# A change to a kernel

A Trainium2 kernel in raw Bass. Each change is traced through the code before it is run; then its result is given, and at the end why.

## The inputs

From the reference program:

~~~python
kernel_name = 'mk_gnn_resnorm_d4_gnn_r16_01fff4'
~~~

The reference program's inputs, by name, type and shape:

~~~text
x: float32 [6250, 128]
src: int32 [100000]
dst: int32 [100000]
edge_attr_3: float32 [100000, 3]
edge_weight: float32 [100000]
L0_gnn_W_att_w: float32 [128, 128]
L0_gnn_W_att_b: float32 [128]
L0_gnn_W1_w: float32 [128, 128]
L0_gnn_W1_b: float32 [128]
L0_gnn_W2_w: float32 [128, 128]
L0_gnn_W2_b: float32 [128]
L0_gnn_a: float32 [256, 1]
L1_gnn_Wq: float32 [128, 128]
L1_gnn_Wk: float32 [128, 128]
L1_gnn_Wv: float32 [128, 128]
L1_gnn_We: float32 [3, 4]
L1_gnn_Wo: float32 [128, 128]
L1_gnn_bo: float32 [128]
L1_gnn_Wm: float32 [256, 128]
L1_gnn_bm: float32 [128]
L2_gnn_We1: float32 [256, 64]
L2_gnn_be1: float32 [64]
L2_gnn_We2: float32 [64, 64]
L2_gnn_be2: float32 [64]
L2_gnn_Wn1: float32 [192, 128]
L2_gnn_bn1: float32 [128]
L2_gnn_Wn2: float32 [128, 128]
L2_gnn_bn2: float32 [128]
L3_gnn_W1: float32 [128, 128]
L3_gnn_b1: float32 [128]
L3_gnn_W2: float32 [128, 128]
L3_gnn_b2: float32 [128]
~~~

## The kernel

This version passes the check below. Parts that the changes do not touch are left out, as marked.

~~~python
import concourse.bass as bass
from concourse import mybir
from contextlib import ExitStack
F32 = mybir.dt.float32
BF16 = mybir.dt.bfloat16
I32 = mybir.dt.int32
U32 = mybir.dt.uint32
ALU = mybir.AluOpType
ACT = mybir.ActivationFunctionType
AX = mybir.AxisListType
P = 128
D = 128
N, E = 6250, 100000
ET = -(-E // P)
BT = 4
NT = -(-N // (P * BT)) * BT
NB = NT // BT
NP = NT * P
G = 4
RING = 4
USED = -(-N // P)
STEPS = -(-(ET + USED - 1) // (G * RING)) * G * RING
GROUPS = STEPS // G
ITERS = GROUPS // RING
SB = -(-STEPS // P)
COLS = SB * P
CG = 8
CRING = 12
CSLOTS = CG * CRING
# ... lines 30 to 33 left out
AW = 132
H, HD = 4, 32
EH = 64
PAD_DST = 1 << 20
SORT = 8 * P
SORT_TILES = SORT
KEY_TOP = 1 << 30
KEY_BITS = 13
KEY_PAD = 511.75
SCALE = float(HD) ** -0.5
EPS = 1e-5
BIG = 1e30
class Chain:
    def __init__(self, eng, sem, base=0):
        self.eng, self.sem, self.base, self.n = eng, sem, base, 0
    def __call__(self, instruction):
        self.n += 1
        return instruction.then_inc(self.sem, 1)
    def wait(self):
        self.eng.wait_ge(self.sem, self.base + self.n)
# ... lines 54 to 63 left out
def build(nc, x, edge_i, edge_f, W_att_w, W_att_b, W1_w, W1_b, W2_w, W2_b, a_vec,
# ... lines 65 to 67 left out
    with ctx:
        def sb(name, shape, dt=F32):
            return ctx.enter_context(nc.sbuf_tensor(name, shape, dt))
        early, early_sems = ExitStack(), []
        def sem(name, early_only=True):
            if early_only and early_sems is not None:
                early_sems.append(early.enter_context(nc.semaphore(name)))
                return early_sems[-1]
# ... lines 76 to 82 stand in the diff
        t4 = dram("table_gcn2", [NP, D])
        sorted_dram = dram("sorted_dram", [SORT_TILES, P])
        step2_slot_dram = nc.dram_tensor("step2_slot_dram", [COLS], I32, kind="Internal").ap()
        step2_node_dram = nc.dram_tensor("step2_node_dram", [COLS], I32, kind="Internal").ap()
# ... lines 87 to 94 left out
        ring = arena[:, NT * 3 * D // 2:NT * 3 * D // 2 + RING * G * 2 * D].rearrange("p (s d) -> p s d", s=RING * G)
        conv_ring = arena[:, 0:CSLOTS * D]
        ROW2 = 3 * EH // 2
        at = [CSLOTS * ROW2]
        mlp_ring = arena[:, 0:at[0]].bitcast(BF16)
        def arena_rows(words, rows=P):
# ... lines 101 to 106 left out
        dst_score = look[:, 0:NT, :].rearrange("p t c -> p (t c)").bitcast(F32)[:, 0:NP]
        dis = sb("dis", [P, NT])
        neg_max = sb("neg_max", [P, NT + G - 1])
# ... lines 110 to 116 stand in the diff
        ew_now = sb("ew_now", [P, RING * CG])
        bias_now = sb("bias_now", [P, RING, G * H])
        hot = sb("hot", [P, RING, G, P], BF16)
        hotf = sb("hotf", [P, RING, G, P])
        hotT = sb("hotT", [P, RING, G * P], BF16)
        wide = sb("wide", [P, RING, G, AW])
        lg = sb("lg", [P, RING, 2, G * H])
        small = sb("small", [P, RING, 8 * G])
        junk = sb("junk", [P, 2, G * D])
        put_i = sb("put_i", [P, RING, G], I32)
        iota_i = sb("iota_i", [P, P], I32)
        iota = sb("iota", [P, P])
        iota_b = sb("iota_b", [P, P], BF16)
        ident = sb("ident", [P, P])
        ident_b = sb("ident_b", [P, P], BF16)
# ... lines 132 to 137 stand in the diff
        eps = sb("eps", [P, 1])
        w_in = sb("w_in", [P, 3, D])
# ... lines 140 to 164 left out
        ringf = ring[:, :, :].rearrange("p a b -> p (a b)")
        tA, tB, tC, tX, tN, tY = (ringf[:, n * BT * D:(n + 1) * BT * D].rearrange("p (t d) -> p t d", t=BT) for n in range(6))
        tT0 = ringf[:, 6 * BT * D:6 * BT * D + BT * AW].rearrange("p (t c) -> p t c", t=BT)
# ... lines 168 to 174 left out
        last_i = key[0:1, 0:ET].bitcast(I32)
        tabf = tab[:, :, :].rearrange("p t c -> p (t c)")
# ... lines 177 to 191 left out
        rel2 = tabf[:, keep:keep + COLS]
        dst2_t = tabf[:, keep + COLS:keep + 2 * COLS].bitcast(I32)
        pair = [ctx.enter_context(nc.psum_tensor(f"pair{n}", [P, 1024], F32)) for n in range(4)]
# ... lines 195 to 202 stand in the diff
        zeros2 = wide[0:1, :, :, :].rearrange("p a b c -> p (a b c)")[:, P + 2 * CG * EH:2 * P + 3 * CG * EH].bitcast(BF16)[:, 0:512]
        hot8 = hotf[:, :, :, :].rearrange("p a b c -> p (a b c)").rearrange("p (k u e) -> p k u e", k=2, u=CG)
# ... lines 205 to 207 left out
        slot_i = sb("slot_i", [P, SB], I32)
        rounds = sem("gather_rounds", False)
        gathered = [sem(f"gathered{g}", False) for g in range(RING)]
        conv_gathered = [sem(f"conv_gathered{g}", False) for g in range(CRING)]
        conv_count = [0] * CRING
        slots_out = sem("slots_out", False)
        gcount = [0]
        v, s_, t_, q_ = nc.vector, nc.scalar, nc.tensor, nc.gpsimd
        loaded_dst, loaded_w, loaded_x = sem("loaded_dst"), sem("loaded_w"), sem("loaded_x")
        iota_made, const_made = sem("iota_made"), sem("const_made")
        prep_v = sem("prep_vector")
        node_out, steps_got, keys_done, tiles_done = sem("node_out"), sem("steps_got"), sem("keys_done"), sem("tiles_done")
# ... lines 220 to 225 stand in the diff
        with nc.Block() as block:
            @block.sync
            def _(sp):
                with nc.allow_non_contiguous_dma(reason="last dst of each tile, columns of biases"):
                    sp.dma_start(last_i[:, :], edge_i[:, 2 * P - 1:2 * P].rearrange("t one -> one t")).then_inc(loaded_dst, 16)
# ... lines 231 to 263 left out
                    sp.dma_start(xs[:, :, :], x.rearrange("(t p) d -> p t d", p=P)).then_inc(loaded_x, 16)
                    sp.wait_ge(rows_cleared, 1)
# ... lines 266 to 271 stand in the diff
                    sp.dma_start(step_node[:, :], step_node_dram.rearrange("(one s) -> one s", one=1)).then_inc(node_in, 16)
                    sp.wait_ge(slots_done, 1)
                    sp.dma_start(step_slot_dram.rearrange("(b p) -> p b", p=P), slot_i[:, :]).then_inc(slots_out, 16)
                sp.wait_ge(loaded_x, 16)
# ... lines 276 to 288 stand in the diff
                for b in range(SB):
                    at = bass.IndirectOffsetOnAxis(ap=put_i[:, :, :].rearrange("p a b -> p (a b)")[:, b:b + 1].bitcast(U32), axis=0)
                    q_.indirect_dma_start(got_i[:, b, :], None, edge_i, at).then_inc(steps_got, 16)
                    q_.indirect_dma_start(got_f[:, b, :], None, edge_f, at).then_inc(steps_got, 16)
# ... lines 293 to 295 left out
            def _(dve):
                ch = Chain(dve, prep_v)
                v.memset(tile_rows[:, :, 0, :], 0)
                v.memset(tile_rows[:, :, 1, :], PAD_DST).then_inc(rows_cleared, 1)
# ... lines 300 to 336 left out
                v.tensor_copy(slot_i[:, :], slot).then_inc(slots_done, 1)
                dve.wait_ge(loaded_tiles, 16 * SB)
                v.tensor_copy(tile_rows_f.rearrange("p (b r) -> p b r", b=SB), tile_rows[:, :, 0, :]).then_inc(tiles_ready, 1)
# ... lines 340 to 342 left out
                v.tensor_copy(part_i[:, :], small[:, 0, 0:SB]).then_inc(tiles_done, 1)
                ch(v.tensor_scalar(out=small[:, 3, 0:SB], in0=small[:, 2, 0:SB], scalar1=float(P), scalar2=None, op0=ALU.mult))
# ... lines 345 to 350 stand in the diff
                for b in range(SB):
# ... lines 352 to 354 left out
                for b in range(SB):
                    at = slice(b * P, (b + 1) * P)
# ... lines 357 to 413 left out
        def tiles(b):
            return bass.ds(b * BT, BT)
# ... lines 416 to 419 left out
        def place(k, g, placed, *columns):
            for now, every in columns + ((idx_now, src_i),):
                last = s_.copy(now[:, g * G:(g + 1) * G], every[:, bass.ds(k * G, G)])
            last.then_inc(placed, 1)
# ... lines 424 to 456 left out
        def normalize(ch, b, y, outs, std):
# ... lines 458 to 460 left out
            for u in range(BT):
                last = v.tensor_scalar(out=outs[u], in0=y[:, u, :], scalar1=mv[:, u, 0:1], scalar2=stat[:, u, 6:7],
                                       op0=ALU.subtract, op1=ALU.mult)
            return last
# ... lines 465 to 670 stand in the diff
        assert SHARE * NB <= COLS
        with nc.Block() as block:
            @block.gpsimd
            def _(pool):
                pool.sem_inc(x_T, 1)
                with pool.Fori(0, NB) as b:
                    pool.wait_ge(x_T, b + 1)
                    pool.sem_inc(rounds, 1)
                    q_.tensor_copy(tX[:, :, :], xs[:, tiles(b), :]).then_inc(x_staged, 1)
# ... lines 680 to 694 left out
            def _(act):
                with act.Fori(0, NB) as b:
                    act.wait_ge(x_T, b + 2)
                    s_.copy(rT[:, 0, :], bank[0][:, :]).then_inc(xT_kept, 1)
                    act.wait_ge(score_mm, b + 1)
                    s_.activation(dst_score[:, bass.ds(b * BT * P, BT * P)], bank[3][:, :], ACT.Identity, bias=wad[:, 1:2])
# ... lines 701 to 725 left out
            def _(sp):
# ... lines 727 to 776 stand in the diff
                    nodes = nodes_of(dve, regs, g)
                    dve.wait_ge(l0_placed, k + 1)
# ... lines 779 to 794 left out
                    v.scalar_tensor_tensor(out=lg[:, g, 1, 0:G], in0=lg[:, g, 0, 0:G], scalar=0.01, in1=lg[:, g, 0, 0:G],
                                           op0=ALU.mult, op1=ALU.max).then_inc(l0_logit, 1)
                def back(i, g):
                    k = i * RING + g
                    nodes = nodes_of(dve, regs, g)
                    def add(u):
                        here = flat(acc[:, bass.ds(nodes[u], 1), 0:D + 2])
                        if u:
                            dve.wait_ge(l0_acc[u - 1], k + 1)
                        else:
                            dve.wait_ge(l0_sum, k + 1)
                            dve.wait_ge(l0_acc[G - 1], k + 2)
# ... lines 807 to 823 stand in the diff
             "hn", "c", "mixed", "prod", "prodT", "prodT_kept", "mm", "xn", "xnT", "xnT_kept", "kv_mm", "q_mm", "kv_kept", "q0",
# ... lines 825 to 991 left out
            def _(pool):
                with pool.Fori(0, ITERS) as i:
                    for g in range(RING):
                        gather(pool, i * RING + g, g, t1, 2 * D, l1_placed, t1_out)
# ... lines 996 to 1050 left out
                def turn(i, g):
                    pe.wait_ge(l1_hot, i * RING + g + 1)
                    for u in range(G):
                        last = t_.transpose(TR[:, :].bitcast(BF16)[:, u * P:(u + 1) * P], hot[:, g, u, :], ident_b[:, :])
                    last.then_inc(l1_hotT, 1)
# ... lines 1056 to 1164 left out
            def _(sp):
                for used in early_sems[0::4]:
                    sp.sem_clear(used)
            @block.scalar
            def _(act):
                for used in early_sems[1::4]:
                    act.sem_clear(used)
            @block.vector
            def _(dve):
                for used in early_sems[2::4]:
                    dve.sem_clear(used)
            @block.tensor
            def _(pe):
                for used in early_sems[3::4]:
                    pe.sem_clear(used)
# ... lines 1180 to 1421 left out
                def turn(k, g):
                    pe.wait_ge(l2_hot, k + 1)
                    at_least(pe, l2_hot_kept, k, 0)
                    for u in range(CG):
                        last = t_.transpose(TR.bitcast(BF16)[:, u * P:(u + 1) * P], hot_b8[:, g % 2, u, :], ident_b[:, :])
                    last.then_inc(l2_hotT, 1)
# ... lines 1428 to 1676 left out
                    def step(i, g, k):
                        act.wait_ge(summed, k + 1)
                        if not isinstance(k, int) or k + LAG + 1 < CTILE_GROUPS:
                            place_tiles(k + LAG + 1, (g + LAG + 1) % CRING)
                        place_steps(k + RING, g + RING).then_inc(placed, 1)
# ... lines 1682 to 1770 left out
            def _(act):
                with act.Fori(0, NB) as b:
                    act.wait_ge(n4_rT, b + 1)
                    s_.activation(rT[:, 0, :], bank[0][:, :], ACT.Relu, bias=bg1c[:, 0:1]).then_inc(n4_rT_kept, 1)
            @block.gpsimd
            def _(pool):
                pool.wait_ge(n4_own, NB)
                q_.memset(acc_all[:, :, :], 0.0)
            @block.sync
            def _(sp):
                sp.sem_inc(n4_kept, 1)
                with sp.Fori(0, NB) as b:
                    sp.wait_ge(n4_kept, b + 2)
                    sp.dma_start(t4.rearrange("(t p) c -> p t c", p=P)[:, tiles(b), :], tab[:, tiles(b), 0:D]).then_inc(t4_out, 16)
                sp.wait_ge(t4_out, 16 * NB)
# ... lines 1786 to 1811 left out
            def _(act):
                with act.Fori(0, NB) as b:
                    root(act, b, n5_var, n5_std)
# ... lines 1815 to 1827 left out
            def _(sp):
                with sp.Fori(0, NB) as b:
                    sp.wait_ge(n5_done, b + 1)
                    sp.dma_start(out.rearrange("(t p) c -> p t c", p=P)[:, tiles(b), :], tab[:, tiles(b), 0:D]).then_inc(n5_out, 16)
                sp.wait_ge(n5_out, 16 * NB)
# ... lines 1833 to 1857 left out
~~~

## The check

Each version is built for the chip and then run in the instruction-level simulator with its race detector on. The run must end, and the outputs must be finite and agree with the reference within bounds. A version can fail by a data race, a semaphore race, a deadlock, NaN or inf, wrong values, a read of memory that it has not written, or a refusal by the build. The simulator fills memory that was never written with NaN and refuses most reads of bytes that still belong to an earlier tile.

## Change 1, to the kernel above

~~~diff
--- before.py
+++ after.py
@@ -76,7 +76,7 @@
             return ctx.enter_context(nc.semaphore(name))
         def dram(name, shape):
             return nc.dram_tensor(name, shape, F32, kind="Internal").ap()
-        t0 = dram("table_attention", [NP, AW])
+        t0 = dram("table_attention", [NP, 2 * D])
         t1 = dram("table_key_value", [NP, 2 * D])
         t2 = nc.dram_tensor("table_edge_mlp", [NP, 3 * EH], BF16, kind="Internal").ap()
         t3 = dram("table_gcn1", [NP, D])
@@ -110,7 +110,7 @@
         src_i = sb("src_i", [P, COLS], I32)
         rel = sb("rel", [P, COLS])
         ew = sb("ew", [P, COLS])
-        key = sb("key", [P, COLS])
+        key = sb("key", [P, SORT])
         step_node = sb("step_node", [1, COLS], I32)
         idx_now = sb("idx_now", [P, CSLOTS], I32)
         rel_now = sb("rel_now", [P, CSLOTS])
@@ -132,6 +132,8 @@
         part_i = sb("part_i", [P, SB], I32)
         part = sb("part", [P, SB])
         sign = sb("sign", [P, 2])
+        part1 = sb("part1", [P, SB])
+        tiny = sb("tiny", [P, 4, SB])
         sign_i = sb("sign_i", [P, 1], I32)
         pick_last = sb("pick_last", [P, P])
         ones = sb("ones", [P, P])
@@ -195,8 +197,9 @@
         bank = [pair[n // 2][:, (n % 2) * 512:(n % 2 + 1) * 512] for n in range(8)]
         tile_rows = ringf[:, 0:2 * COLS].bitcast(I32).rearrange("p (b e r) -> p b e r", b=SB, e=2)
         tile_rows_f = ringf[:, 2 * COLS:3 * COLS]
-        sort_a = ringf[:, 2 * COLS:2 * COLS + SORT]
-        sort_b = ringf[:, 2 * COLS + SORT:2 * COLS + 2 * SORT]
+        pad_key = tile_rows_f.rearrange("p (b r) -> p b r", b=SB)
+        sort_a = hot[:, :, :, :].rearrange("p a b c -> p (a b c)").bitcast(F32)
+        sort_b = hotT[:, :, :].rearrange("p a b -> p (a b)").bitcast(F32)
         hot_b8 = hot[:, :, :, :].rearrange("p a b c -> p (a b c)").rearrange("p (k u e) -> p k u e", k=2, u=CG)
         hotT8 = hotT[:, :, :].rearrange("p a b -> p (a b)").rearrange("p (k e) -> p k e", k=2)
         s2 = wide[:, :, :, :].rearrange("p a b c -> p (a b c)")[:, P:P + 2 * CG * EH].rearrange("p (k e) -> p k e", k=2)
@@ -220,6 +223,7 @@
         rows_ready, rows_T, rows_kept = sem("rows_ready"), sem("rows_T"), sem("rows_kept")
         w_T, scratch_used, node_in = sem("w_T"), sem("scratch_used"), sem("node_in")
         tile_row_done, keys_T = sem("tile_row_done"), sem("keys_T")
+        sort_v, pick_made, t0_filled = sem("sort_vector"), sem("pick_made"), sem("t0_filled")
         rows_cleared, loaded_tiles, slots_done, tiles_ready, tiles_T = (
             sem("rows_cleared"), sem("loaded_tiles"), sem("slots_done"), sem("tiles_ready"), sem("tiles_T"))
         NW = [0]
@@ -266,6 +270,7 @@
                     for b in range(SB):
                         n = min(P, ET - b * P)
                         sp.dma_start(tile_rows[0:n, b, :, :].rearrange("p e r -> p (e r)"), edge_i[b * P:b * P + n, :]).then_inc(loaded_tiles, 16)
+                    sp.dma_start(t0[:, AW:2 * D], x[:, AW - D:D]).then_inc(t0_filled, 16)
                     sp.wait_ge(tiles_done, 1)
                     sp.dma_start(step_node_dram.rearrange("(b p) -> p b", p=P), part_i[:, :]).then_inc(node_out, 16)
                     sp.wait_ge(node_out, 16)
@@ -276,13 +281,17 @@
                 sp.wait_ge(loaded_w, NW[0])
                 sp.wait_ge(node_in, 16)
                 sp.wait_ge(slots_out, 16)
+                sp.wait_ge(t0_filled, 16)
             @block.gpsimd
             def _(pool):
                 q_.iota(iota_i[:, :], pattern=[[1, P]], base=0, channel_multiplier=0).then_inc(iota_made, 1)
                 q_.iota(part_i[:, :], pattern=[[P, SB]], base=0, channel_multiplier=1).then_inc(iota_made, 1)
                 q_.iota(src_i[0:1, 0:ET], pattern=[[1, ET]], base=0, channel_multiplier=0).then_inc(iota_made, 1)
                 q_.memset(ident[:, :], 0.0).then_inc(iota_made, 1)
-                pool.wait_ge(iota_made, 4)
+                q_.memset(pick_last[:, :], 0.0).then_inc(iota_made, 1)
+                pool.wait_ge(iota_made, 5)
+                q_.affine_select(out=pick_last[:, :], in_=pick_last[:, :], compare_op=ALU.not_equal, fill=1.0,
+                                 base=1 - P, pattern=[[0, P]], channel_multiplier=1).then_inc(pick_made, 1)
                 q_.affine_select(out=ident[:, :], in_=ident[:, :], compare_op=ALU.not_equal, fill=1.0,
                                  base=0, pattern=[[-1, P]], channel_multiplier=1).then_inc(const_made, 1)
                 pool.wait_ge(keys_done, 1)
@@ -345,6 +354,25 @@
                 dve.wait_ge(tiles_T, 1)
                 ch(v.tensor_copy(src_t[:, 0:512], bank[6][:, :]))
                 ch(v.tensor_copy(src_t[:, 512:COLS], bank[7][:, 0:COLS - 512]))
+                keys_i = key[:, 0:COLS].bitcast(I32).rearrange("p (b r) -> p b r", b=SB)
+                ch(v.tensor_scalar(out=keys_i, in0=tile_rows[:, :, 0, :], scalar1=KEY_BITS, scalar2=KEY_TOP,
+                                   op0=ALU.logical_shift_left, op1=ALU.bitwise_or))
+                ch(v.tensor_scalar(out=pad_key, in0=tile_rows[:, :, 1, :], scalar1=float(1 << KEY_BITS), scalar2=KEY_PAD, op0=ALU.is_ge, op1=ALU.mult))
+                ch(v.tensor_copy(sign_i[:, :], part[:, 0:1]))
+                ch(v.memset(key[:, COLS:SORT], KEY_PAD))
+                ch(v.tensor_scalar(out=part1[:, :], in0=part[:, :], scalar1=1.0, scalar2=None, op0=ALU.add))
+                ch.wait()
+                ch(v.tensor_tensor(out=keys_i, in0=keys_i, in1=tile_rows[:, :, 1, :], op=ALU.bitwise_or))
+                ch(v.tensor_scalar(out=sign_i[:, :], in0=sign_i[:, :], scalar1=1, scalar2=None, op0=ALU.bitwise_and))
+                ch.wait()
+                ch(v.tensor_tensor(out=key[:, 0:COLS], in0=key[:, 0:COLS], in1=tile_rows_f, op=ALU.max))
+                ch(v.tensor_copy(sign[:, 1:2], sign_i[:, :]))
+                ch.wait()
+                odd = key[:, :].rearrange("p (m h) -> p m h", h=2)[:, :, 1]
+                ch(v.tensor_scalar(out=odd, in0=odd, scalar1=-1.0, scalar2=None, op0=ALU.mult))
+                ch(v.tensor_scalar(out=sign[:, 0:1], in0=sign[:, 1:2], scalar1=-2.0, scalar2=1.0, op0=ALU.mult, op1=ALU.add))
+                ch.wait()
+                ch(v.tensor_scalar(out=sign[:, 1:2], in0=sign[:, 0:1], scalar1=-1.0, scalar2=None, op0=ALU.mult))
                 dve.wait_ge(steps_got, 32 * SB)
                 ch(v.tensor_copy(got_if, got_i))
                 ch.wait()
@@ -465,206 +493,6 @@
         def root(act, b, var, std):
             act.wait_ge(var, b + 1)
             s_.activation(stat[:, :, 6], mv[:, :, 1], ACT.Sqrt, bias=eps[:, 0:1]).then_inc(std, 1)
-        (sort_v, sort_rows, sort_T, sort_kept, sort_written, sort_last, sort_lastB, sort_steps, sort_got, sort_rel, sort_relT, sort_slots, sort_nodes,
-         sort_out, sort_iota, sort_pick) = (sem(f"sort_{n}") for n in (
-             "vector", "rows", "T", "kept", "written", "last", "last_spread", "steps", "got", "rel", "rel_T", "slots", "nodes", "out", "iota", "pick"))
-        TURNS = 15
-        with nc.Block() as block:
-            tile_iota_i = tabf[:, 0:SORT].bitcast(I32)
-            tile_iota = tabf[:, SORT:2 * SORT]
-            last_tile_i = tabf[:, 2 * SORT:3 * SORT].bitcast(I32)
-            last_tile = ringf[:, 0:SORT]
-            picked = ringf[:, SORT:SORT + COLS].bitcast(I32)
-            turned = []
-            @block.vector
-            def _(dve):
-                ch = Chain(dve, sort_v)
-                now, then = sort_a, sort_b
-                def ordered(a, b, lo, hi, swapped=None):
-                    for out, op in ((lo, ALU.min), (hi, ALU.max)):
-                        if swapped is None:
-                            ch(v.tensor_tensor(out=out, in0=a, in1=b, op=op))
-                        else:
-                            neg, plain = (b, a) if swapped else (a, b)
-                            ch(v.scalar_tensor_tensor(out=out, in0=neg, scalar=-1.0, in1=plain, op0=ALU.mult, op1=op))
-                def merge(source, out, d):
-                    x, y = (t.rearrange("p (m h d) -> p m h d", h=2, d=d) for t in (source, out))
-                    ordered(x[:, :, 0, :], x[:, :, 1, :], y[:, :, 0, :], y[:, :, 1, :])
-                def first_merge(source, out, k, limit):
-                    if 2 * k <= limit:
-                        x, y = (t.rearrange("p (m s h d) -> p m s h d", s=2, h=2, d=k // 2) for t in (source, out))
-                        for s in range(2):
-                            ordered(x[:, :, s, 0, :], x[:, :, s, 1, :], y[:, :, s, 0, :], y[:, :, s, 1, :], swapped=(s == 0))
-                    else:
-                        x, y = (t.rearrange("p (m h d) -> p m h d", h=2, d=k // 2) for t in (source, out))
-                        ordered(x[:, :, 0, :], x[:, :, 1, :], y[:, :, 0, :], y[:, :, 1, :], swapped=True)
-                keys_i = now[:, 0:COLS].bitcast(I32).rearrange("p (b r) -> p b r", b=SB)
-                pads = then[:, 0:COLS].rearrange("p (b r) -> p b r", b=SB)
-                ch(v.tensor_scalar(out=keys_i, in0=tile_rows[:, :, 0, :], scalar1=KEY_BITS, scalar2=KEY_TOP,
-                                   op0=ALU.logical_shift_left, op1=ALU.bitwise_or))
-                ch(v.tensor_scalar(out=pads, in0=tile_rows[:, :, 1, :], scalar1=float(1 << KEY_BITS), scalar2=KEY_PAD, op0=ALU.is_ge, op1=ALU.mult))
-                ch(v.tensor_copy(sign_i[:, :], part[:, 0:1]))
-                ch(v.memset(now[:, COLS:SORT], KEY_PAD))
-                ch.wait()
-                ch(v.tensor_tensor(out=keys_i, in0=keys_i, in1=tile_rows[:, :, 1, :], op=ALU.bitwise_or))
-                ch(v.tensor_scalar(out=sign_i[:, :], in0=sign_i[:, :], scalar1=1, scalar2=None, op0=ALU.bitwise_and))
-                ch.wait()
-                ch(v.tensor_tensor(out=now[:, 0:COLS], in0=now[:, 0:COLS], in1=then[:, 0:COLS], op=ALU.max))
-                ch(v.tensor_copy(sign[:, 1:2], sign_i[:, :]))
-                ch.wait()
-                odd = now.rearrange("p (m h) -> p m h", h=2)[:, :, 1]
-                ch(v.tensor_scalar(out=odd, in0=odd, scalar1=-1.0, scalar2=None, op0=ALU.mult))
-                ch(v.tensor_scalar(out=sign[:, 0:1], in0=sign[:, 1:2], scalar1=-2.0, scalar2=1.0, op0=ALU.mult, op1=ALU.add))
-                ch.wait()
-                ch(v.tensor_scalar(out=sign[:, 1:2], in0=sign[:, 0:1], scalar1=-1.0, scalar2=None, op0=ALU.mult))
-                k = 2
-                while k < SORT:
-                    ch.wait()
-                    first_merge(now, then, k, SORT)
-                    now, then = then, now
-                    d = k // 4
-                    while d:
-                        ch.wait()
-                        merge(now, then, d)
-                        now, then = then, now
-                        d //= 2
-                    k *= 2
-                half = SORT // 2
-                ch.wait()
-                ch(v.tensor_scalar(out=ringf[:, 0:half], in0=now[:, half:SORT], scalar1=sign[:, 1:2], scalar2=None, op0=ALU.mult))
-                ch.wait()
-                for out, op in ((then[:, 0:half], ALU.min), (then[:, half:SORT], ALU.max)):
-                    ch(v.scalar_tensor_tensor(out=out, in0=now[:, 0:half], scalar=sign[:, 0:1], in1=ringf[:, 0:half], op0=ALU.mult, op1=op))
-                now, then = then, now
-                d = half // 2
-                def merges(d):
-                    nonlocal now, then
-                    while d:
-                        ch.wait()
-                        merge(now, then, d)
-                        now, then = then, now
-                        d //= 2
-                def turn():
-                    nonlocal now, then
-                    ch.wait()
-                    turned.append((now, then))
-                    dve.sem_inc(sort_rows, 1)
-                    now, then = then, now
-                    dve.wait_ge(sort_kept, 2 * len(turned))
-                merges(d)
-                k = 2
-                while k <= P:
-                    turn()
-                    first_merge(now, then, k, P)
-                    now, then = then, now
-                    merges(k // 4)
-                    turn()
-                    merge(now, then, half)
-                    now, then = then, now
-                    merges(half // 2)
-                    k *= 2
-                turn()
-                assert len(turned) == TURNS
-                source = now
-                ch(v.tensor_scalar(out=dst2_t.rearrange("q (p b) -> q b p", b=SORT // P),
-                                   in0=source.bitcast(I32).rearrange("q (b p) -> q b p", p=P)[:, :, 0:COLS * P // SORT],
-                                   scalar1=(1 << KEY_BITS) - 1, scalar2=None, op0=ALU.bitwise_and))
-                ch(v.tensor_scalar(out=last_tile_i, in0=source.bitcast(I32), scalar1=KEY_BITS + 7, scalar2=63,
-                                   op0=ALU.logical_shift_right, op1=ALU.bitwise_and))
-                ch.wait()
-                v.tensor_copy(last_tile, last_tile_i).then_inc(sort_last, 1)
-                dve.wait_ge(sort_iota, 1)
-                ch(v.tensor_copy(tile_iota, tile_iota_i))
-                ch.wait()
-                dve.wait_ge(sort_lastB, 1)
-                keys2 = last_tile_i.bitcast(F32)
-                dve.wait_ge(sort_last, 1)
-                ch(v.tensor_add(keys2, tile_iota, pair[1][:, :]))
-                ch.wait()
-                ch(v.memset(tile_iota, 1.0))
-                ch.wait()
-                for b in range(SB):
-                    ch.wait()
-                    ch(v.scalar_tensor_tensor(out=tabf[:, 0:SORT], in0=keys2, scalar=part[:, b:b + 1], in1=tile_iota,
-                                              op0=ALU.is_lt, op1=ALU.mult, accum_out=small[:, 0, b:b + 1]))
-                ch.wait()
-                e, node = small[:, 1, 0:SB], small[:, 2, 0:SB]
-                ch(v.tensor_scalar(out=e, in0=small[:, 0, 0:SB], scalar1=float(ET - 1), scalar2=None, op0=ALU.min))
-                ch.wait()
-                v.tensor_copy(put_i[:, :, :].rearrange("p a b -> p (a b)")[:, 0:SB], e).then_inc(sort_steps, 1)
-                ch(v.tensor_sub(node, part[:, :], e))
-                ch.wait()
-                ch(v.tensor_scalar(out=small[:, 3, 0:SB], in0=node, scalar1=float(P), scalar2=None, op0=ALU.mult))
-                ch(v.tensor_scalar(out=node, in0=node, scalar1=float(NT - 1), scalar2=None, op0=ALU.min))
-                ch.wait()
-                v.tensor_copy(part_i[:, :], node).then_inc(sort_nodes, 1)
-                for m in (8 * CSLOTS, 4 * CSLOTS, 2 * CSLOTS, CSLOTS):
-                    ch(v.tensor_scalar(out=small[:, 3, SB:2 * SB], in0=e, scalar1=float(m), scalar2=float(-m), op0=ALU.is_ge, op1=ALU.mult))
-                    ch.wait()
-                    ch(v.tensor_add(e, e, small[:, 3, SB:2 * SB]))
-                    ch.wait()
-                v.tensor_copy(slot_i[:, :], e).then_inc(sort_slots, 1)
-                dve.wait_ge(sort_got, 16 * SB)
-                ch(v.tensor_scalar(out=picked, in0=picked, scalar1=KEY_BITS, scalar2=(1 << KEY_BITS) - 1,
-                                   op0=ALU.logical_shift_right, op1=ALU.bitwise_and))
-                ch.wait()
-                src2 = tabf[:, 0:COLS]
-                ch(v.tensor_copy(src2, picked))
-                ch.wait()
-                for b in range(SB):
-                    at = slice(b * P, (b + 1) * P)
-                    last = v.tensor_scalar(out=src2[:, at], in0=src2[:, at], scalar1=small[:, 3, b:b + 1], scalar2=None, op0=ALU.subtract)
-                last.then_inc(sort_rel, 1)
-                dve.wait_ge(sort_relT, 1)
-                v.tensor_copy(rel2[:, 0:512], bank[0])
-                ch(v.tensor_copy(rel2[:, 512:COLS], bank[1][:, 0:COLS - 512]))
-                ch.wait()
-            @block.tensor
-            def _(pe):
-                for n, (rows, _) in enumerate(turned):
-                    pe.wait_ge(sort_rows, n + 1)
-                    for b in range(SORT // P):
-                        last = t_.transpose(pair[0][:, b * P:(b + 1) * P], rows[:, b * P:(b + 1) * P], ident[:, :])
-                        if b % 4 == 3:
-                            last.then_inc(sort_T, 1)
-                pe.wait_ge(sort_pick, 1)
-                pe.wait_ge(sort_last, 1)
-                for h in range(2):
-                    last = t_.matmul(bank[2 + h][:, :], pick_last[:, :], last_tile[:, h * 512:(h + 1) * 512], start=True, stop=True)
-                last.then_inc(sort_lastB, 1)
-                pe.wait_ge(sort_rel, 1)
-                for b in range(SB):
-                    last = t_.transpose(bank[b // 4][:, b % 4 * P:(b % 4 + 1) * P], tabf[:, b * P:(b + 1) * P], ident[:, :])
-                last.then_inc(sort_relT, 1)
-            @block.scalar
-            def _(act):
-                for n, (_, columns) in enumerate(turned):
-                    for h in range(2):
-                        act.wait_ge(sort_T, 2 * n + h + 1)
-                        s_.copy(columns[:, h * 512:(h + 1) * 512], bank[h]).then_inc(sort_kept, 1)
-            @block.gpsimd
-            def _(pool):
-                q_.iota(tile_iota_i, pattern=[[1, SORT // P], [SORT // P, P]], base=0, channel_multiplier=0).then_inc(sort_iota, 1)
-                q_.memset(pick_last[:, :], 0.0).then_inc(sort_out, 1)
-                pool.wait_ge(sort_out, 1)
-                q_.affine_select(out=pick_last[:, :], in_=pick_last[:, :], compare_op=ALU.not_equal, fill=1.0,
-                                 base=1 - P, pattern=[[0, P]], channel_multiplier=1).then_inc(sort_pick, 1)
-                pool.wait_ge(sort_steps, 1)
-                pool.wait_ge(sort_written, 16)
-                for b in range(SB):
-                    at = bass.IndirectOffsetOnAxis(ap=put_i[:, :, :].rearrange("p a b -> p (a b)")[:, b:b + 1].bitcast(U32), axis=0)
-                    q_.indirect_dma_start(picked.bitcast(F32)[:, b * P:(b + 1) * P], None, sorted_dram, at).then_inc(sort_got, 16)
-            @block.sync
-            def _(sp):
-                final = turned[-1][0]
-                sp.wait_ge(sort_rows, TURNS)
-                sp.dma_start(sorted_dram.rearrange("(p t) e -> p (t e)", p=P), final).then_inc(sort_written, 16)
-                with nc.allow_non_contiguous_dma(reason="step tables"):
-                    sp.wait_ge(sort_nodes, 1)
-                    sp.dma_start(step2_node_dram.rearrange("(b p) -> p b", p=P), part_i[:, :]).then_inc(sort_out, 16)
-                    sp.wait_ge(sort_slots, 1)
-                    sp.dma_start(step2_slot_dram.rearrange("(b p) -> p b", p=P), slot_i[:, :]).then_inc(sort_out, 16)
-                sp.wait_ge(sort_out, 33)
         x_staged, x_T, xT_kept, t0_mm, t0_kept, score_mm, t0_out, t0_free, n0_v = (
             sem(f"n0_{n}") for n in ("x_staged", "x_T", "xT_kept", "t0_mm", "t0_kept", "score_mm", "t0_out", "t0_free", "vector"))
         SHARE = -(-STEPS // NB)
@@ -727,50 +555,182 @@
                 sp.sem_inc(t0_free, 1)
                 with sp.Fori(0, NB) as b:
                     sp.wait_ge(t0_kept, b + 2)
-                    sp.dma_start(t0.rearrange("(t p) c -> p t c", p=P)[:, tiles(b), :], tT0[:, :, :]).then_inc(t0_out, 16)
+                    sp.dma_start(t0.rearrange("(t p) c -> p t c", p=P)[:, tiles(b), 0:AW], tT0[:, :, :]).then_inc(t0_out, 16)
                     sp.wait_ge(t0_out, 16 * b + 16)
                     sp.sem_inc(t0_free, 1)
         l0_placed, l0_logit, l0_wide, l0_sum, l0_v, l0_p = (
             sem(f"l0_{n}") for n in ("placed", "logit", "wide", "sum", "vector", "prob"))
         l0_acc = [sem(f"l0_acc{u}") for u in range(G)]
+        (sort_rows, sort_T, sort_kept, sort_written, sort_last, sort_lastB, sort_steps, sort_got, sort_rel, sort_relT, sort_slots, sort_nodes,
+         sort_out) = (sem(f"sort_{n}") for n in (
+             "rows", "T", "kept", "written", "last", "last_spread", "steps", "got", "rel", "rel_T", "slots", "nodes", "out"))
+        turned, late = [], {}
+        def unrolled(step):
+            for k in range(GROUPS):
+                step(k // RING, k % RING, min(k, RING), min(GROUPS - 1 - k, RING))
         with nc.Block() as block:
-            @block.gpsimd
-            def _(pool):
-                with pool.Fori(0, ITERS) as i:
-                    for g in range(RING):
-                        gather(pool, i * RING + g, g, t0, AW, l0_placed, t0_out)
-            @block.scalar
-            def _(act):
-                for k in range(RING):
-                    place(k, k, l0_placed, (rel_now, rel), (ew_now, ew))
-                with act.Fori(0, ITERS) as i:
-                    for g in range(RING):
-                        k = i * RING + g
-                        act.wait_ge(l0_logit, k + 1)
-                        s_.activation(small[:, g, 0:G], lg[:, g, 1, 0:G], ACT.Exp).then_inc(l0_p, 1)
-                        s_.copy(wide[:, g, :, D + 1], ew_now[:, g * G:(g + 1) * G])
-                        act.wait_ge(l0_p, k + 1)
-                        for u in range(G):
-                            last = s_.activation(wide[:, g, u, 0:D + 1], ring[:, g * G + u, 0:D + 1], ACT.Identity,
-                                                 scale=small[:, g, u:u + 1])
-                        last.then_inc(l0_wide, 1)
-                        act.wait_ge(l0_wide, k + 1)
-                        place(k + RING, g, l0_placed, (rel_now, rel), (ew_now, ew))
-            @block.tensor
-            def _(pe):
-                with pe.Fori(0, ITERS) as i:
-                    for g in range(RING):
-                        k = i * RING + g
-                        pe.wait_ge(l0_wide, k + 1)
-                        pe.wait_ge(l0_acc[G - 1], k + 1)
-                        for u in range(G):
-                            last = t_.matmul(bank[2 * (g % 2) + u // 2][:, (u % 2) * AW:(u % 2) * AW + D + 2],
-                                             hotf[:, g, u, :], wide[:, g, u, 0:D + 2], start=True, stop=True)
-                        last.then_inc(l0_sum, 1)
             @block.vector
             def _(dve):
                 regs = node_regs(dve, "l0_node", RING)
-                def step(i, g, past):
+                now_at = [0]
+                def sorting():
+                    ch = Chain(dve, sort_v)
+                    now, then, other = key[:, :], sort_a, sort_b
+                    def ordered(a, b, lo, hi, negated=None):
+                        for out, op in ((lo, ALU.min), (hi, ALU.max)):
+                            if negated is None:
+                                ch(v.tensor_tensor(out=out, in0=a, in1=b, op=op))
+                            else:
+                                neg, plain = (b, a) if negated else (a, b)
+                                ch(v.scalar_tensor_tensor(out=out, in0=neg, scalar=-1.0, in1=plain, op0=ALU.mult, op1=op))
+                    def merge(source, out, d):
+                        x, y = (t.rearrange("p (m h d) -> p m h d", h=2, d=d) for t in (source, out))
+                        ordered(x[:, :, 0, :], x[:, :, 1, :], y[:, :, 0, :], y[:, :, 1, :])
+                    def first_merge(source, out, k, limit):
+                        if 2 * k <= limit:
+                            x, y = (t.rearrange("p (m s h d) -> p m s h d", s=2, h=2, d=k // 2) for t in (source, out))
+                            for s in range(2):
+                                ordered(x[:, :, s, 0, :], x[:, :, s, 1, :], y[:, :, s, 0, :], y[:, :, s, 1, :], negated=(s == 0))
+                        else:
+                            x, y = (t.rearrange("p (m h d) -> p m h d", h=2, d=k // 2) for t in (source, out))
+                            ordered(x[:, :, 0, :], x[:, :, 1, :], y[:, :, 0, :], y[:, :, 1, :], negated=True)
+                    def turn():
+                        ch.wait()
+                        turned.append((now_at[0], now, then))
+                        dve.sem_inc(sort_rows, 1)
+                    half = SORT // 2
+                    k = 2
+                    while k < SORT:
+                        ch.wait()
+                        first_merge(now, then, k, SORT)
+                        now, then, other = then, (other if k == 2 else now), None
+                        yield
+                        d = k // 4
+                        while d:
+                            ch.wait()
+                            merge(now, then, d)
+                            now, then = then, now
+                            yield
+                            d //= 2
+                        k *= 2
+                    ch.wait()
+                    ch(v.tensor_scalar(out=key[:, 0:half], in0=now[:, half:SORT], scalar1=sign[:, 1:2], scalar2=None, op0=ALU.mult))
+                    ch.wait()
+                    for out, op in ((then[:, 0:half], ALU.min), (then[:, half:SORT], ALU.max)):
+                        ch(v.scalar_tensor_tensor(out=out, in0=now[:, 0:half], scalar=sign[:, 0:1], in1=key[:, 0:half], op0=ALU.mult, op1=op))
+                    now, then = then, now
+                    yield
+                    d = half // 2
+                    while d:
+                        ch.wait()
+                        merge(now, then, d)
+                        now, then = then, now
+                        if d > 1:
+                            yield
+                        d //= 2
+                    k = 2
+                    while k <= P:
+                        turn()
+                        now, then = then, now
+                        yield
+                        yield
+                        dve.wait_ge(sort_kept, 2 * len(turned))
+                        first_merge(now, then, k, P)
+                        now, then = then, now
+                        d = k // 4
+                        while d:
+                            yield
+                            ch.wait()
+                            merge(now, then, d)
+                            now, then = then, now
+                            d //= 2
+                        turn()
+                        now, then = then, now
+                        yield
+                        yield
+                        dve.wait_ge(sort_kept, 2 * len(turned))
+                        merge(now, then, half)
+                        now, then = then, now
+                        d = half // 2
+                        while d:
+                            yield
+                            ch.wait()
+                            merge(now, then, d)
+                            now, then = then, now
+                            d //= 2
+                        k *= 2
+                    turn()
+                    now, then = then, now
+                    yield
+                    yield
+                    dve.wait_ge(sort_kept, 2 * len(turned))
+                    columns = now.bitcast(I32)
+                    last_i = key[:, :].bitcast(I32)
+                    ch(v.tensor_scalar(out=dst2_t.rearrange("q (p b) -> q b p", b=SORT // P),
+                                       in0=columns.rearrange("q (b p) -> q b p", p=P)[:, :, 0:COLS * P // SORT],
+                                       scalar1=(1 << KEY_BITS) - 1, scalar2=None, op0=ALU.bitwise_and))
+                    yield
+                    ch(v.tensor_scalar(out=last_i, in0=columns, scalar1=KEY_BITS + 7, scalar2=63,
+                                       op0=ALU.logical_shift_right, op1=ALU.bitwise_and))
+                    yield
+                    by_block = dict(b=SORT // P)
+                    ch.wait()
+                    dve.wait_ge(sort_written, 16)
+                    v.tensor_tensor(out=then.rearrange("q (b p) -> q b p", **by_block), in0=last_i.rearrange("q (b p) -> q b p", **by_block),
+                                    in1=iota[:, 1:1 + SORT // P].unsqueeze(2).to_broadcast([P, SORT // P, P]), op=ALU.add).then_inc(sort_last, 1)
+                    late["last"] = (now_at[0], then)
+                    yield
+                    yield
+                    dve.wait_ge(sort_lastB, 1)
+                    ch(v.scalar_tensor_tensor(out=key[:, :].rearrange("q (b p) -> q b p", **by_block),
+                                              in0=iota[:, :].unsqueeze(1).to_broadcast([P, SORT // P, P]), scalar=float(SORT // P),
+                                              in1=pair[3][:, :].rearrange("q (b p) -> q b p", **by_block), op0=ALU.mult, op1=ALU.add))
+                    counts, e, node, base = (tiny[:, n, :] for n in range(4))
+                    for b in range(SB):
+                        yield
+                        ch.wait()
+                        ch(v.scalar_tensor_tensor(out=now, in0=key[:, :], scalar=part1[:, b:b + 1], in1=key[:, :],
+                                                  op0=ALU.is_lt, op1=ALU.min, accum_out=counts[:, b:b + 1]))
+                    yield
+                    ch.wait()
+                    ch(v.tensor_scalar(out=e, in0=counts, scalar1=float(ET - 1), scalar2=None, op0=ALU.min))
+                    ch.wait()
+                    v.tensor_copy(put_i[:, :, :].rearrange("p a b -> p (a b)")[:, 0:SB], e).then_inc(sort_steps, 1)
+                    ch(v.tensor_sub(node, part[:, :], e))
+                    yield
+                    ch.wait()
+                    ch(v.tensor_scalar(out=base, in0=node, scalar1=float(P), scalar2=None, op0=ALU.mult))
+                    ch(v.tensor_scalar(out=node, in0=node, scalar1=float(NT - 1), scalar2=None, op0=ALU.min))
+                    ch.wait()
+                    v.tensor_copy(part_i[:, :], node).then_inc(sort_nodes, 1)
+                    for m in (8 * CSLOTS, 4 * CSLOTS, 2 * CSLOTS, CSLOTS):
+                        yield
+                        ch(v.tensor_scalar(out=counts, in0=e, scalar1=float(m), scalar2=float(-m), op0=ALU.is_ge, op1=ALU.mult))
+                        ch.wait()
+                        ch(v.tensor_add(e, e, counts))
+                        ch.wait()
+                    v.tensor_copy(slot_i[:, :], e).then_inc(sort_slots, 1)
+                    late["steps"] = now_at[0]
+                    yield
+                    picked = key[:, 0:COLS].bitcast(I32)
+                    dve.wait_ge(sort_got, 16 * SB)
+                    ch(v.tensor_scalar(out=picked, in0=picked, scalar1=KEY_BITS, scalar2=(1 << KEY_BITS) - 1,
+                                       op0=ALU.logical_shift_right, op1=ALU.bitwise_and))
+                    ch.wait()
+                    src2 = then[:, 0:COLS]
+                    ch(v.tensor_copy(src2, picked))
+                    ch.wait()
+                    for b in range(SB):
+                        at = slice(b * P, (b + 1) * P)
+                        last = v.tensor_scalar(out=src2[:, at], in0=src2[:, at], scalar1=base[:, b:b + 1], scalar2=None, op0=ALU.subtract)
+                    last.then_inc(sort_rel, 1)
+                    late["rel"] = src2
+                    dve.wait_ge(sort_relT, 1)
+                    v.tensor_copy(rel2[:, 0:512], bank[4])
+                    ch(v.tensor_copy(rel2[:, 512:COLS], bank[5][:, 0:COLS - 512]))
+                    ch.wait()
+                sort = sorting()
+                def step(i, g, past, left):
                     k = i * RING + g
                     ch = Chain(dve, l0_v, 2 * k)
                     add = back(*later(i, g, -2)) if past >= 2 else lambda u: None
@@ -807,17 +767,99 @@
                         v.tensor_add(here, here, bank[2 * (g % 2) + u // 2][:, (u % 2) * AW:(u % 2) * AW + D + 2]).then_inc(l0_acc[u], 1)
                     return add
                 def step_and_load(i, g, past, left):
-                    step(i, g, past)
+                    step(i, g, past, left)
                     if left:
                         j, h = later(i, g, 1)
                         load_nodes(dve, regs, j * RING + h, h)
+                    if past >= 2:
+                        now_at[0] = i * RING + g
+                        next(sort, None)
                 dve.sem_inc(l0_acc[G - 1], 2)
                 load_nodes(dve, regs, 0, 0)
-                edge_rounds(dve, step_and_load)
+                unrolled(step_and_load)
                 for g in range(RING - 2, RING):
                     add = back(ITERS - 1, g)
                     for u in range(G):
                         add(u)
+                for _ in sort:
+                    pass
+            @block.gpsimd
+            def _(pool):
+                with pool.Fori(0, ITERS) as i:
+                    for g in range(RING):
+                        gather(pool, i * RING + g, g, t0, D + 2, l0_placed, t0_out)
+                pool.wait_ge(sort_steps, 1)
+                pool.wait_ge(sort_written, 16)
+                for b in range(SB):
+                    at = bass.IndirectOffsetOnAxis(ap=put_i[:, :, :].rearrange("p a b -> p (a b)")[:, b:b + 1].bitcast(U32), axis=0)
+                    q_.indirect_dma_start(key[:, b * P:(b + 1) * P], None, sorted_dram, at).then_inc(sort_got, 16)
+            @block.sync
+            def _(sp):
+                sp.wait_ge(sort_rows, len(turned))
+                sp.dma_start(sorted_dram.rearrange("(p t) e -> p (t e)", p=P), turned[-1][1]).then_inc(sort_written, 16)
+                with nc.allow_non_contiguous_dma(reason="step tables"):
+                    sp.wait_ge(sort_nodes, 1)
+                    sp.dma_start(step2_node_dram.rearrange("(b p) -> p b", p=P), part_i[:, :]).then_inc(sort_out, 16)
+                    sp.wait_ge(sort_slots, 1)
+                    sp.dma_start(step2_slot_dram.rearrange("(b p) -> p b", p=P), slot_i[:, :]).then_inc(sort_out, 16)
+                sp.wait_ge(sort_out, 32)
+            @block.scalar
+            def _(act):
+                turns = {at: (n, columns) for n, (at, _, columns) in enumerate(turned)}
+                def keep_turned(n, columns):
+                    for h in range(2):
+                        act.wait_ge(sort_T, 2 * n + h + 1)
+                        s_.copy(columns[:, h * 512:(h + 1) * 512], bank[4 + h]).then_inc(sort_kept, 1)
+                def step(i, g, past, left):
+                    k = i * RING + g
+                    act.wait_ge(l0_logit, k + 1)
+                    s_.activation(small[:, g, 0:G], lg[:, g, 1, 0:G], ACT.Exp).then_inc(l0_p, 1)
+                    s_.copy(wide[:, g, :, D + 1], ew_now[:, g * G:(g + 1) * G])
+                    act.wait_ge(l0_p, k + 1)
+                    for u in range(G):
+                        last = s_.activation(wide[:, g, u, 0:D + 1], ring[:, g * G + u, 0:D + 1], ACT.Identity,
+                                             scale=small[:, g, u:u + 1])
+                    last.then_inc(l0_wide, 1)
+                    act.wait_ge(l0_wide, k + 1)
+                    if k + RING < GROUPS:
+                        place(k + RING, g, l0_placed, (rel_now, rel), (ew_now, ew))
+                    if k in turns:
+                        keep_turned(*turns[k])
+                for k in range(RING):
+                    place(k, k, l0_placed, (rel_now, rel), (ew_now, ew))
+                unrolled(step)
+            @block.tensor
+            def _(pe):
+                turns = {at: (n, rows) for n, (at, rows, _) in enumerate(turned)}
+                def turn(n, rows):
+                    pe.wait_ge(sort_rows, n + 1)
+                    for b in range(SORT // P):
+                        last = t_.transpose(pair[2][:, b * P:(b + 1) * P], rows[:, b * P:(b + 1) * P], ident[:, :])
+                        if b % 4 == 3:
+                            last.then_inc(sort_T, 1)
+                def spread_last(last_tile):
+                    pe.wait_ge(pick_made, 1)
+                    pe.wait_ge(sort_last, 1)
+                    for h in range(2):
+                        last = t_.matmul(bank[6 + h], pick_last[:, :], last_tile[:, h * 512:(h + 1) * 512], start=True, stop=True)
+                    last.then_inc(sort_lastB, 1)
+                def step(i, g, past, left):
+                    k = i * RING + g
+                    pe.wait_ge(l0_wide, k + 1)
+                    pe.wait_ge(l0_acc[G - 1], k + 1)
+                    for u in range(G):
+                        last = t_.matmul(bank[2 * (g % 2) + u // 2][:, (u % 2) * AW:(u % 2) * AW + D + 2],
+                                         hotf[:, g, u, :], wide[:, g, u, 0:D + 2], start=True, stop=True)
+                    last.then_inc(l0_sum, 1)
+                    if k in turns:
+                        turn(*turns[k])
+                    if k == late["last"][0]:
+                        spread_last(late["last"][1])
+                unrolled(step)
+                pe.wait_ge(sort_rel, 1)
+                for b in range(SB):
+                    last = t_.transpose(bank[4 + b // 4][:, b % 4 * P:(b % 4 + 1) * P], late["rel"][:, b * P:(b + 1) * P], ident[:, :])
+                last.then_inc(sort_relT, 1)
         gcount[0] += ITERS
         (n1_hn, n1_c, n1_mixed, n1_prod, n1_prodT, n1_prodT_kept, n1_mm, n1_xn, n1_xnT, n1_xnT_kept, n1_kv_mm, n1_q_mm, n1_kv_kept, n1_q0,
          n1_cx, n1_q_rest, n1_q1, n1_split, t1_out, t1_free, n1_copied, n1_v, n1_deg, n1_dis, n1_var, n1_std) = (sem(f"n1_{n}") for n in (
~~~

### Trace

1. Hunks in order.
 - `t0` becomes `[NP, 2 * D]`; `key` widens from COLS to SORT words; `part1` and `tiny` are new.
 - `sort_a`/`sort_b` move from `ringf` to F32 views of `hot`/`hotT`; `pad_key` views `tile_rows_f`.
 - `sort_v`, `pick_made`, `t0_filled` are now made with the prep semaphores. SP fills t0 columns 132..255 from x and waits for it.
 - Pool builds `pick_last` in prep (`iota_made` reaches 5). DVE builds the sort keys and `sign` in prep.
 - The separate sort block is removed. The t0 store targets `0:AW`.
 - The l0 block is unrolled on DVE, ACT and PE. The sort becomes a DVE generator. PE uses pair[2], bank 6 and bank 7; ACT copies turns; Pool and SP get tails after their l0 work.

2. Constants: ET = 782, USED = 49, STEPS = 832, GROUPS = 208, ITERS = 52, SB = 7, COLS = 896, SORT = 1024, NT = 52, NP = 6656.

3. Sizes. `hot` holds 4*4*128 = 2048 bf16, which is 1024 F32; `hotT` likewise. `key` grows by 512 B per partition, `part1` is 28 B and `tiny` is 112 B. The SBUF total cannot be formed because many allocations are left out.

4. t0 fill. The destination is 256-132 = 124 columns and the source `x[:, 4:128]` is 124. The n0 store writes 0..131, so the two are disjoint. `sp.wait_ge(t0_filled, 16)` closes completion within prep. The body of `gather`, which takes D+2 as its width, is left out.

5. `pick_last`. The fifth increment follows the old four on Pool, and `pool.wait_ge(iota_made, 5)` precedes both selects, so the memset is complete. The fill falls at p - 127 = 0, partition 127. PE waits `pick_made`. This is in order.

6. Prep keys. Does `pad_key` overwrite `tile_rows_f` while PE transposes it? `dve.wait_ge(tiles_T, 1)` stands ahead of it. The dependent DVE pairs are separated by `ch.wait()`. All 1024 words of `key` are written: 896 by keys and 128 by the memset. The last use of `last_i`, an alias in `key`, is left out.

7. PSUM in l0. Sums use bank `2 * (g % 2) + u // 2`, which is 0..3. Turns use banks 4 and 5, and the spread uses 6 and 7. ACT reads bank 4 after the first `sort_T`, while PE may write bank 5. The Trainium skill's PSUM page makes a collision a matter of the same bank and quadrant, so this is clean. The next turn's transposes need the next `sort_rows`, which DVE issues after `sort_kept` 2*len(turned).

8. Buffer rotation. At k=2, key goes to sort_a, then `now` = sort_a and `then` = sort_b. At k=4, sort_a goes to sort_b, and `then` = sort_a. `key` is then free, and serves as scratch for the negated half. Nothing is lost.

9. Generator placement. `next(sort, None)` runs when `past >= 2`, so call c occurs at DVE step k = c+1, for 206 calls (k = 2..207). Yields are counted as follows.
 - First loop: k = 2^j gives j yields for j = 1..9, total 45.
 - Cross-sign merge: 1, total 46.
 - d = 256..2: 8, total 54.
 - Column/row loop: for j = 1..7, 2 + (j-1) + 2 + 9 = j+12; sum 28+84 = 112, total 166.
 - Last turn: 2, total 168. There are 15 turns.
 - `dst2_t` 169, `last_i` 170, after `sort_last` 171 and 172, counting loop 173..179, then 180 and 181, the four m values 182..185, and after `slot_i` 186.

10. A first turn by hand. It is reached in call 55, at k = 56. PE step 56 needs `l0_wide` 57, from ACT step 56, from DVE `l0_logit` 57, which is issued before the sort call. PE then waits `sort_rows` 1. DVE runs steps 57 and 58; step 58's back of 56 needs PE's sum 57, issued before the turn. DVE waits `sort_kept` 2 after step 58. ACT copies after its step 56. No cycle arises.

11. Last turn at k = 168. SP waits `sort_rows` 15 and stores the old rows. Call 171 (k = 172) waits `sort_written` before overwriting `then`. PE spreads at step 172 and DVE waits `sort_lastB` at k = 174. These progress.

12. Final resumption. Call 187 comes after yield 186, so it runs at k = 188, not in the trailing `for _ in sort` drain. It starts with `dve.wait_ge(sort_got, 16 * SB)`, that is 112. Who raises it? Only Pool, with `indirect_dma_start(key[...]...)`, placed after `with pool.Fori(0, ITERS)` has issued all 208 gathers.

13. Can Pool finish those gathers while DVE stands after step 188? Gather k takes indices from `idx_now` written by `place` and is passed `l0_placed`. ACT places k+4 in step k, after `act.wait_ge(l0_logit, k + 1)`. With DVE stopped, `l0_logit` is 189. ACT completes step 188 and places group 192, then step 189 waits for 190 for ever. Groups 193..207 are never placed.

14. Does `gather` truly wait on that semaphore? Its body is left out, but `l0_placed` is its argument, and without the wait the indices in the reused slot would be unordered. ACT and PE would in any case be starved only by DVE; the sole escape would be a gather ignoring placement.

15. Could the count be wrong enough to move call 187 into the drain? That needs 20 more yields before `sort_got`; only after step 207 would ACT have what it needs. The individual loops in step 9 check out, and the 15 turns agree with the removed `TURNS = 15`. The wait stays inside the loop.

16. The cycle: DVE waits `sort_got`; Pool waits a placement of group 193; ACT waits `l0_logit` 190; DVE would raise that in step 189. The removed block had Pool gather sorted rows with no l0 work ahead, so this ordering is new.

17. Other places. `sort_out` now needs 32, matching two DMAs without the memset's increment. `key` is refilled after `sort_steps`, which follows the counting reads. No other certain fault shows.

18. Forecast: the cycle in step 16 holds on every schedule and is met before any output is compared. A left-out detail could produce an earlier race or a build refusal, but none is visible. A hang is expected.

Verdict before the run: it deadlocks (chance of passing: 5 in 100).

### Result

The version deadlocked.

~~~text
DeadlockException: Deadlock detected!
simulate(): machine quiescent with 28 timeline(s) still parked — deadlock:
  core 0 I-17153: parked on SemWait { wait: SyncWait { sync_type: semaphore, id: 170, ant_name: Some("sort_got"), wait_mode: sem_ge_imm, wait_value: Some(112), wait_reg: None }, receive_overhead_ns: 7 }
  core 0 I-18894: parked on SemWait { wait: SyncWait { sync_type: semaphore, id: 153, ant_name: Some("l0_placed"), wait_mode: sem_ge_reg, wait_value: None, wait_reg: Some("Pool_tmp_18891") }, receive_overhead_ns: 8 }
  core 0 I-21318: parked on SemWait { wait: SyncWait { sync_type: semaphore, id: 154, ant_name: Some("l0_logit"), wait_mode: sem_ge_imm, wait_value: Some(190), wait_reg: None }, receive_overhead_ns: 8 }
[cut]
~~~

## Trying a fix

Steps 12 to 16 found this fault. DVE is parked on `sort_got` at 112, reached after step 188 of the unrolled loop. ACT is parked on `l0_logit` at 190, and Pool on `l0_placed`, so Pool never reaches the indirect DMAs that raise `sort_got`.

~~~diff
--- before.py
+++ after.py
@@ -772,5 +772,5 @@
                         j, h = later(i, g, 1)
                         load_nodes(dve, regs, j * RING + h, h)
-                    if past >= 2:
+                    if past >= 2 and "steps" not in late:
                         now_at[0] = i * RING + g
                         next(sort, None)
~~~

`late["steps"]` is set just before the yield that precedes the `sort_got` wait, so the loop stops resuming the sort there and the trailing drain does the rest. By then DVE has issued all of its steps, so ACT can place group 207 and Pool can reach its tail. `late["rel"]` is still set before the PE code is built. No storage or semaphore count changes. The remaining risk is a race or wrong values in the tail or later blocks, which this run never reached. Chance of passing: 84 in 100.

The patched version stopped with an error in the simulator.

~~~text
RuntimeError: Attempt to update semaphore #170 n5_std but it's being used by a software dma
~~~

### A second try, on top of the first

The first fault is gone, and a second one that it hid now shows: the run passes the `sort_got` wait and reaches the update of `n5_std`. The error gives `n5_std` semaphore #170, the id that the deadlock message gave to `sort_got`. `sort_got` is raised by `q_.indirect_dma_start`, a software DMA. It is made by `sem` without `False`, so it joins `early_sems` and its id is handed out again once `early` closes; the simulator refuses an update of it by a compute engine. The change moved the sort semaphores behind those of n0 and l0, which likely put `sort_got` among the reused ids. A repair can keep its id for the whole kernel, as `gathered` and `conv_gathered` do. Making it beside `slots_out` does that. `steps_got` is also early, but keeps its place and passed before.

~~~diff
--- before.py
+++ after.py
@@ -215,4 +215,5 @@
         conv_count = [0] * CRING
         slots_out = sem("slots_out", False)
+        sort_got = sem("sort_got", False)
         gcount = [0]
         v, s_, t_, q_ = nc.vector, nc.scalar, nc.tensor, nc.gpsimd
@@ -562,7 +563,7 @@
             sem(f"l0_{n}") for n in ("placed", "logit", "wide", "sum", "vector", "prob"))
         l0_acc = [sem(f"l0_acc{u}") for u in range(G)]
-        (sort_rows, sort_T, sort_kept, sort_written, sort_last, sort_lastB, sort_steps, sort_got, sort_rel, sort_relT, sort_slots, sort_nodes,
+        (sort_rows, sort_T, sort_kept, sort_written, sort_last, sort_lastB, sort_steps, sort_rel, sort_relT, sort_slots, sort_nodes,
          sort_out) = (sem(f"sort_{n}") for n in (
-             "rows", "T", "kept", "written", "last", "last_spread", "steps", "got", "rel", "rel_T", "slots", "nodes", "out"))
+             "rows", "T", "kept", "written", "last", "last_spread", "steps", "rel", "rel_T", "slots", "nodes", "out"))
         turned, late = [], {}
         def unrolled(step):
~~~

`sort_got` now comes from `ctx` and stays out of `early_sems`, so no later semaphore can take its id and no engine clears it. It still counts 112 once. The number of semaphores live in the early phase is unchanged, and twelve names match twelve strings. One id fewer is free afterwards, and the shifted ids could bring `steps_got` or another software-DMA semaphore into reuse, which looks unlikely. Wrong values in the last outputs remain possible. Chance of passing: 84 in 100.

The patched version passed the check.

The run confirms that both faults are gone and outputs agree; the patched version was not run on a chip. The patch cures both. It gives up overlap of the tail (`sort_got`, `src2`, `sort_relT`) with l0; keeping that overlap at step 188 would need Pool's sort gathers and PE's last transposes moved into their l0 loops. Why the old allocation passed, and which ids are reused, remains a guess at left-out behaviour. The semaphore hunks were tested only with the first patch.

## Why change 1 failed

The deciding rule comes from the code: each engine's stream waits in order, so a wait spread into a loop must not need a producer that stands behind work fed by that loop's later steps. Before the change, the sort had a block of its own, in which Pool had no l0 gathers ahead of the sorted rows.

The first patch keeps the rest of the sort behind all 208 steps. That removes the cycle rather than hiding it. It also moves `dve.wait_ge(sort_relT, 1)`, which PE meets only after `unrolled(step)`.

The second fault follows a rule that the simulator's message shows: a semaphore in use by a software DMA may not be updated by another kind of producer later. Before the change the sort semaphores were made ahead of those of n0 and l0, and that order likely kept this id out of reuse.

A chip would likely hang on the first fault too (not run), since the Trainium skill's hang-debugging page names unsatisfiable semaphore waits as a cause of hangs.

The trace in hindsight. The forecast was right. Steps 9, 12, 13 and 16 decided it, and their counts hold.

Step 15 is false: "only after step 207 would ACT have what it needs". ACT places the last group, 207, in its step 203, which needs `l0_logit` 204, so DVE's step 203 suffices for `sort_got`.

Step 17 is false: "No other certain fault shows". The same resumption holds `dve.wait_ge(sort_relT, 1)`, which PE raises only after `unrolled(step)`; that would hang at k = 188 too. The trace also missed the reuse of the id of `sort_got`, which the first try's run showed. The patched version has neither fault.

Step 1 is wrong in one detail that does not matter here: SP has no l0 work in that block, so its sort stores are its whole stream there and not a tail.

Step 14 rested on the left-out body of `gather`; the message's `l0_placed` wait settles it.

To carry over. When straight-line work is spread over the steps of another loop by a generator, count the yields to find the step at which each wait falls, and check that its producer on another engine does not stand behind a loop that still needs the waiting engine's later steps. When semaphores are made in a new order and some ids are handed out again, keep one that a software DMA raises out of the reused set.
